# A change to a kernel

A Trainium2 kernel in raw Bass. Each change is traced through the code before it is run; then its result is given, and at the end why.

## The inputs

From the reference program:

~~~python
kernel_name = 'mk_vit_tower_d1_tok_img768_r4_f00210'
~~~

The reference program's inputs, by name, type and shape:

~~~text
x: float32 [16, 3, 64, 64]
L0_tok_W0: float32 [64, 48]
L0_tok_b0: float32 [64]
L0_tok_W1: float32 [64, 192]
L0_tok_b1: float32 [64]
L0_tok_W2: float32 [64, 768]
L0_tok_b2: float32 [64]
L0_tok_Wf: float32 [192, 192]
L0_tok_bf: float32 [192]
L0_tok_idx0: int32 [4096]
L0_tok_idx1: int32 [1024]
L0_tok_idx2: int32 [256]
L0_attn_W_attn: float32 [192, 576]
L0_attn_b_attn: float32 [576]
L0_attn_W_proj: float32 [192, 192]
L0_attn_b_proj: float32 [192]
L0_ffn_weights_in: float32 [21, 192]
L0_ffn_weights_out: float32 [21, 192]
~~~

## The kernel

This version passes the check below. Parts that the changes do not touch are left out, as marked.

~~~python
import concourse.bass as bass
from concourse import mybir
from contextlib import ExitStack
B, CH, IMG = 16, 3, 64
GP, EMB = 16, 64
D = 3 * EMB
S = IMG * IMG // GP
P = 128
TT = S // P
NT = B * TT
H, HS = 12, 16
HALF = D // 2
F0, F1, F2 = CH, 4 * CH, 16 * CH
T1, T2 = S // 4, S // 16
NODES = 21
NP = 32
QD = 4
BLOCKS = 2 * D // P
CHUNKS = (IMG // 2) ** 2 // P
OHRING = 3
NQ = NT // QD
NA, NB = 4 * QD, 6 * QD
KO = 6 * NODES
EPS = 1e-5
PARTS = 3
KQ = 6 * HS
KM = KQ + 2
G = 3
HG = H // G
SU = 9
VRING, RING = 4, 4
REST = D - P
SQ = 32
SCALE = 0.25
LOWEST = -3.0e38
ROUNDS = (slice(2, 3), slice(0, 2))
TERMS = (((0, 1, 2), (3, 4), (5,)), ((0, 3, 5), (1, 4), (2,)))
def after(engine, semaphore, count):
    if count > 0:
        engine.wait_ge(semaphore, count)
class Image:
    def __init__(self, pair, off):
        self.pair, self.off = pair, off
        number = off if isinstance(pair, int) else None
        self.first, self.second, self.late, self.last = number == 0, number == 1, number == B - 2, number == B - 1
    def __add__(self, n):
        return Image(self.pair, self.off + n)
    def __sub__(self, n):
        return Image(self.pair, self.off - n)
    def count(self, per, more=0):
        return self.pair * (2 * per) + (self.off * per + more)
def vit_tower_kernel(nc, x0, x1, x2, ix0, ix2, w0, w1t, w2t, wft, bcol, bf,
                     wa, bqk, bvc, wp, bp, wint, wext, sel, identf, identb, maskv, interp, onesk, ix1r, iota,
                     out):
    fp32, bf16, i32 = mybir.dt.float32, mybir.dt.bfloat16, mybir.dt.int32
    ALU = mybir.AluOpType
    ACT = mybir.ActivationFunctionType
    AX = mybir.AxisListType
    ctx = ExitStack()
    with ctx:
        def sb(name, shape, dt=fp32):
            return ctx.enter_context(nc.sbuf_tensor(name, shape, dt))
        def sem(name):
            return ctx.enter_context(nc.semaphore(name))
        ID = sb("ID", [P, P])
        CARRY = sb("CARRY", [1, 2])
        WARM = sb("WARM", [1, 2])
        IDB = sb("IDB", [P, P], bf16)
        MASKV = sb("MASKV", [P, S], bf16)
        W0S = sb("W0S", [EMB, GP * F0])
        W1S = sb("W1S", [HALF, 2, EMB])
        W2S = sb("W2S", [2 * F2, GP // 2, EMB])
        WFS = sb("WFS", [P, 3, D])
        WQ = sb("WQ", [P, 2, 2 * P])
        WV = sb("WV", [P, 2, P + D])
        WP = sb("WP", [P, 3, D])
        WIN = sb("WIN", [HALF, 2, NP])
        SEL = sb("SEL", [KO, PARTS])
        W6 = sb("W6", [KO, D], bf16)
        BC = sb("BC", [P, 3])
        BFB = sb("BFB", [P, D])
        BQK = sb("BQK", [P, BLOCKS])
        BVC = sb("BVC", [P, 2])
        BP = sb("BP", [P, D])
        BPV = sb("BPV", [P, D])
        I0 = sb("I0", [P, TT * GP], i32)
        I2 = sb("I2", [P, 2], i32)
        C0 = sb("C0", [GP * F0, D])
        HT = sb("HT", [P, NT, D])
        ST = sb("ST", [P, NT, 6])
        MV = sb("MV", [P, NT, 2])
        VE = sb("VE", [P, NT])
        SD = sb("SD", [P, NT])
        RSTD = sb("RSTD", [P, NT])
        NMR = sb("NMR", [P, NT])
        XN = sb("XN", [P, TT, D])
        XNT = sb("XNT", [P, 2, S])
        PART = [sb(f"PART{i}", [P, BLOCKS, S], bf16) for i in range(2 * PARTS)]
        RES = sb("RES", [P, BLOCKS, S])
        QS = [sb(f"QS{i}", [KM, H, S], bf16) for i in range(RING - 1)]
        KS = [sb(f"KS{i}", [KM, H, S], bf16) for i in range(RING - 1)]
        VA = [sb(f"VA{i}", [P, TT, H, 32]) for i in range(VRING)]
        MX = sb("MX", [P, TT, H])
        MP = sb("MP", [P, TT, 2, H], bf16)
        MT = sb("MT", [2 * H, S], bf16)
        OB = sb("OB", [P, G, S // SQ, SQ])
        RC = sb("RC", [P, G, S // SQ])
        ON = sb("ON", [P, (S + P) // SQ, SQ])
        ONT = sb("ONT", [P, S + P])
        H2 = sb("H2", [P, TT, D])
        ST2 = sb("ST2", [P, TT, 6])
        with ExitStack() as early:
            tok = lambda name, shape, dt=fp32: early.enter_context(nc.sbuf_tensor(name, shape, dt))
            G0 = tok("G0", [P, TT, GP * F0, B])
            G1 = tok("G1", [P, GP // 2 * F1, B])
            G2 = tok("G2", [P, 2 * F2, B])
            G1T = tok("G1T", [HALF, 2, B, T1])
            G2T = tok("G2T", [2 * F2, GP // 2, B, T2])
            X1 = tok("X1", [P, CHUNKS, F1 * B])
            IR = tok("IR", [P, GP * T1], i32)
            IOTA = tok("IOTA", [P, CHUNKS])
            OH = [tok(f"OH{i}", [P, GP * T1]) for i in range(OHRING)]
            E1 = tok("E1", [P, B * T1])
            E2 = tok("E2", [P, B * T2])
            Z2 = tok("Z2", [P, 2, D])
            LHB = tok("LHB", [P, TT, P])
            LH = tok("LH", [P, NT, P])
            RH = tok("RH", [P, B, D])
        WEX, WR = H2[0:KO, 0, :], H2[0:KO, 1, :]
        WPART = ON[0:KO, :, :].rearrange("p t d -> p (t d)").bitcast(bf16)[:, 0:PARTS * D].rearrange("p (n d) -> p n d", n=PARTS)
        PT = sb("PT", [P, SU, 512])
        C6 = sb("C6", [P, NT, KO], bf16)
        JUNK = C6[:, :, :].rearrange("p t k -> p (t k)")
        QS.append(sb("QSL", [KM, H, S], bf16))
        KS.append(sb("KSL", [KM, H, S], bf16))
        WIC = sb("WIC", [HALF, 2, NP])
        X2T = [sb(f"X2T{i}", [HALF, 2, QD * P]) for i in range(2)]
        LGT = [sb(f"LGT{i}", [P, P]) for i in range(2)]
        LG = sb("LG", [P, NT, NP])
        GE = sb("GE", [P, NT, NODES])
        GN = sb("GN", [P, NT, NODES, 2])
        SL = sb("SL", [P, NT, NODES])
        RE = sb("RE", [P, NT, 22])
        QQ = sb("QQ", [P, NT, 10])
        CO = sb("CO", [P, NT, 32])
        CR = sb("CR", [P, NB, NODES])
        CF = [sb(f"CF{i}", [NODES, QD * P]) for i in range(2)]
        OC = sb("OC", [P, 2, 2 * D])
        COT = [sb(f"COT{i}", [KO, QD * P], bf16) for i in range(2)]
        BANK = [ctx.enter_context(nc.psum_tensor(f"bank{i}", [P, 512], fp32)) for i in range(8)]
        ld_first = sem("ld_first")
        ht_ps, ht_ok = sem("ht_ps"), sem("ht_ok")
        ld_idx, ld_const, ld_interp, ld_z2 = sem("ld_idx"), sem("ld_const"), sem("ld_interp"), sem("ld_z2")
        g2_in = sem("g2_in")
        pt_ps, lh_ok, lhb_ok, rhc_ok = sem("pt_ps"), sem("lh_ok"), sem("lhb_ok"), sem("rhc_ok")
        ld_w6, ld_late, carry_init = sem("ld_w6"), sem("ld_late"), sem("carry_init")
        ld_row, oh_ok, oh_ps = sem("ld_row"), sem("oh_ok"), sem("oh_ps")
        x1_in = [sem(f"x1_in{i}") for i in range(CHUNKS)]
        g1a_ok, g1d_ok = sem("g1a_ok"), sem("g1d_ok")
        g0_in = [sem(f"g0_in{t}") for t in range(TT)]
        pe_a, pe_d = sem("pe_a"), sem("pe_d")
        act_a, dve_d = sem("act_a"), sem("dve_d")
        va_init = sem("va_init")
        stat, var_ok, sd_ok, rstd_ok, nmr_ok = sem("stat"), sem("var_ok"), sem("sd_ok"), sem("rstd_ok"), sem("nmr_ok")
        xn_ok, xt_ps, xnt_ok, q_ps, p0_ok, r_ok, p1_ok, p2_ok = [
            sem(n) for n in ("xn_ok", "xt_ps", "xnt_ok", "q_ps", "p0_ok", "r_ok", "p1_ok", "p2_ok")]
        stacked = [[sem(f"stacked_{w}{i}") for i in range(2)] for w in "qk"]
        third_ps, v_ps, v_ok = sem("third_ps"), sem("v_ps"), sem("v_ok")
        s_ps, max_ok, mh_ok, mp_ok, mt_ps, mt_ok = [
            sem(n) for n in ("s_ps", "max_ok", "mh_ok", "mp_ok", "mt_ps", "mt_ok")]
        st_ps, exp_ok, av_ps, ot_ok, cut_ok, carried = [sem(n) for n in ("st_ps", "exp_ok", "av_ps", "ot_ok", "cut_ok", "carried")]
        m_in = sem("m_in")
        rc_ok, on_ok, ont_ok, pj_ps, h2_ok = [
            sem(n) for n in ("rc_ok", "on_ok", "ont_ok", "pj_ps", "h2_ok")]
        w6_ok, lgt_ok, lt_ps, ch_ok, cm_ok, cr_ok, c6_ok = [
            sem(n) for n in ("w6_ok", "lgt_ok", "lt_ps", "ch_ok", "cm_ok", "cr_ok", "c6_ok")]
        sum_ps, wic_ok, tree_init, lga_ok, lgd_ok, sl_ok, slc_ok, x2d_ok = [
            sem(n) for n in ("sum_ps", "wic_ok", "tree_init", "lga_ok", "lgd_ok", "sl_ok", "slc_ok", "x2d_ok")]
        gn_ok, pw_ok = sem("gn_ok"), sem("pw_ok")
        oc_ok, op_ok, od_ok = sem("oc_ok"), sem("op_ok"), sem("od_ok")
        st2_ok, mv2_ok = sem("st2_ok"), sem("mv2_ok")
        ld_ones = sem("ld_ones")
        bpv_ps, bpv_ok, hb_ok = sem("bpv_ps"), sem("bpv_ok"), sem("hb_ok")
        x2t_ps, x2t_ok, lg_ps, ge_ok, tree = [
            sem(n) for n in ("x2t_ps", "x2t_ok", "lg_ps", "ge_ok", "tree")]
        co_ok, cot_ps, cot_ok, o_ps = [
            sem(n) for n in ("co_ok", "cot_ps", "cot_ok", "o_ps")]
        out_ok = sem("out_ok")
        N_FIRST, N_CONST, N_LATE = 9, 5, 6
        S_BANK = [0, 1]
        T_BANK = [2, 3]
        O_BANK = [4, 5]
        MA, MB = 6, 7
        W_BANK = [O_BANK[0], O_BANK[0], MA]
        OUT_BANK = [2, 3, 4, 6]
        ROWS_A, ROWS_B, ROWS_AB, ROWS_C = slice(0, NA), slice(NA, NB), slice(0, NB), slice(NB, NT)
        ADDED = ("dve", "pool", "dve", "pool", "dve", "pool", "dve", "dve")
        PAIRS = B // 2
        ORDER = ((0, 0), (0, 1), (0, 2), (0, 3), (1, 0), (0, 4), (0, 5), (0, 6), (0, 7)) + tuple((1, q) for q in range(1, PAIRS))
        HEADS, SECOND, OTHERS = slice(0, 2 * TT), slice(2 * TT, 4 * TT), slice(4 * TT, NT)
        def parts(b):
            return PART[PARTS * (b.off % 2):PARTS * (b.off % 2 + 1)]
        def logit_bank(k):
            return BANK[MB if k % 2 else O_BANK[1]]
        def token_bank(i):
            return BANK[MB if i < 2 * 4 else S_BANK[i % 2]]
        def copied(i):
            return (x2d_ok, i - 9) if 10 <= i < 14 else (x2t_ok, i + 1 if i < 10 else i - 3)
        def evicted(j):
            k = j // 2
            count = 2 * sum(a == ADDED[k] for a in ADDED[:k]) + j % 2 + 1
            return (od_ok, count) if ADDED[k] == "dve" else (oc_ok, count)
        def added(k):
            count = 2 * sum(a == ADDED[k] for a in ADDED[:k + 1])
            return (od_ok, count) if ADDED[k] == "dve" else (op_ok, count)
        block = ctx.enter_context(nc.Block())
        @block.sync
        def _(sp):
            for t, src in ((I2, ix2), (I0, ix0)):
                sp.dma_start(t[:, :], src).then_inc(ld_idx, 16)
            sp.dma_start(IR[:, :], ix1r.rearrange("(a n) -> a n", a=1).broadcast_to([P, GP * T1])).then_inc(ld_row, 16)
            sp.dma_start(IOTA[:, :], iota).then_inc(ld_row, 16)
            for s in range(CHUNKS):
                sp.dma_start(X1[:, s, :], x1[s * P:(s + 1) * P, :]).then_inc(x1_in[s], 16)
            sp.dma_start(LHB[:, :, :].rearrange("k t n -> k (t n)"), interp).then_inc(ld_interp, 16)
            sp.wait_ge(g2_in, 32)
            sp.dma_start(WEX, wext).then_inc(ld_w6, 16)
            sp.dma_start(SEL[:, :], sel).then_inc(ld_w6, 16)
            sp.dma_start(BQK[:, :], bqk).then_inc(ld_const, 16)
            sp.dma_start(WQ[:, 0, :], wa[0:P, 0:2 * P]).then_inc(ld_const, 16)
            sp.dma_start(WQ[REST:P, 1, :], wa[P:D, 0:2 * P]).then_inc(ld_const, 16)
            sp.dma_start(WV[:, 0, :], wa[REST:D, 2 * P:]).then_inc(ld_const, 16)
            sp.dma_start(WV[0:REST, 1, :], wa[0:REST, 2 * P:]).then_inc(ld_const, 16)
            sp.wait_ge(act_a, 6)
            for b in range(B):
                r = (b % 8) * T2
                sp.dma_start(RH[GP * F0:GP * F0 + T2, b, :], Z2[r:r + T2, b // 8, :]).then_inc(ld_z2, 16)
            sp.dma_start(BVC[:, :], bvc).then_inc(ld_late, 16)
            sp.dma_start(BP[:, :], bp.rearrange("(a n) -> a n", a=1).broadcast_to([P, D])).then_inc(ld_late, 16)
            sp.dma_start(WP[:, :, :], wp.rearrange("(k p) n -> p k n", k=3)).then_inc(ld_late, 16)
            sp.dma_start(IDB[:, :], identb).then_inc(ld_late, 16)
            sp.dma_start(WIN[:, :, :], wint.rearrange("(k p) n -> p k n", k=2)).then_inc(ld_late, 16)
            sp.dma_start(MASKV[:, :], maskv).then_inc(ld_late, 16)
            for i in range(RING):
                if i == RING - 1:
                    sp.wait_ge(oh_ps, CHUNKS)
                sp.dma_start(KS[i][KQ:KM, :, :].rearrange("r h s -> r (h s)"), onesk).then_inc(ld_ones, 16)
            def stack(f, w, n):
                sp.wait_ge((p0_ok, p1_ok, p2_ok)[n], f.count(2, 2))
                dst = (QS, KS)[w][f.off % RING]
                for k in TERMS[w][n]:
                    sp.dma_start(dst[HS * k:HS * (k + 1), :, :].rearrange("r h s -> r (h s)"),
                                 parts(f)[n][EMB * w:EMB * (w + 1), :, :].rearrange("p m s -> p (m s)")).then_inc(stacked[w][f.off % 2], 16)
            def maxima(b):
                sp.wait_ge(mt_ok, b.count(1, 1))
                sp.dma_start(QS[b.off % RING][KQ:KM, :, :], MT[:, :]).then_inc(m_in, 16)
            first = Image(0, 0)
            for part in range(PARTS):
                for w in range(2):
                    stack(first, w, part)
            for n in range(B):
                b, f = Image(0, n), Image(0, n + 1)
                if n + 1 < B:
                    if n > 2:
                        sp.wait_ge(st_ps, SU * (n - 2))
                    stack(f, 1, 0)
                    stack(f, 0, 2)
                    stack(f, 0, 1)
                    stack(f, 1, 2)
                    stack(f, 0, 0)
                    stack(f, 1, 1)
                maxima(b)
            for k in range(NQ - 1):
                sp.wait_ge(*added(k))
                sp.dma_start(out[QD * k * P:QD * (k + 1) * P, :].rearrange("(t p) d -> p t d", p=P),
                             HT[:, QD * k:QD * (k + 1), :]).then_inc(out_ok, 16)
            for i in (B - 2, B - 1):
                sp.wait_ge(od_ok, added(NQ - 1)[1] - (B - 1 - i))
                sp.dma_start(out[S * i:S * (i + 1), :].rearrange("(t p) d -> p t d", p=P),
                             HT[:, TT * i:TT * (i + 1), :]).then_inc(out_ok, 16)
            sp.wait_ge(out_ok, 16 * (NQ + 1))
        @block.gpsimd
        def _(pool):
            pool.memset(CARRY[:, :], 0.0).then_inc(carry_init, 1)
            pool.memset(WARM[:, :], 1.0).then_inc(carry_init, 1)
            pool.wait_ge(carry_init, 2)
            pool.wait_ge(ld_idx, 32)
            for j in range(2):
                pool.indirect_dma_start(G2[:, F2 * j:F2 * (j + 1), :].rearrange("p f b -> p (f b)"), None, x2, bass.IndirectOffsetOnAxis(ap=I2[:, j:j + 1], axis=0)).then_inc(g2_in, 16)
            for t in range(TT):
                for g in range(GP):
                    j = t * GP + g
                    pool.indirect_dma_start(G0[:, t, F0 * g:F0 * (g + 1), :].rearrange("p f b -> p (f b)"), None, x0, bass.IndirectOffsetOnAxis(ap=I0[:, j:j + 1], axis=0)).then_inc(g0_in[t], 16)
            def low(b, w):
                pool.wait_ge(p1_ok, b.count(2, w + 1))
                pool.tensor_tensor(parts(b)[2][:, ROUNDS[w], :], RES[:, ROUNDS[w], :], parts(b)[1][:, ROUNDS[w], :], ALU.subtract).then_inc(p2_ok, 1)
            def biased(b):
                pool.wait_ge(xn_ok, b.count(1, 1))
                if b.first:
                    pool.wait_ge(bpv_ok, 1)
                hv = HT[:, TT * b.off:TT * (b.off + 1), :]
                pool.tensor_tensor(hv, hv, BPV[:, :].rearrange("p (a d) -> p a d", a=1).broadcast_to([P, TT, D]), ALU.add).then_inc(hb_ok, 1)
            def causal(b, g, own):
                n = 2 * g + own
                if not (b.first and n == 0):
                    pool.wait_ge(carried, b.count(6, n))
                pool.wait_ge(exp_ok, b.count(SU, 3 * g + 2 + own))
                pool.tensor_tensor(CARRY[:, 1:2], CARRY[:, 0:1], CARRY[:, 0:1], ALU.add).then_inc(carried, 1)
                for r in ([0, 1], [2])[own]:
                    n = 2 if r < 2 else 4
                    e = PT[:, 3 * g + r, :].rearrange("p (h q) -> p h q", h=n)[:, :, 0:P]
                    pool.affine_select(out=e, in_=e, compare_op=ALU.is_ge, fill=0.0, base=0,
                                       pattern=[[0, n], [1, P]], channel_multiplier=-1).then_inc(cut_ok, 1)
            def max_parts(b):
                pool.wait_ge(max_ok, b.count(SU, SU))
                if not b.first:
                    pool.wait_ge(mt_ps, b.off)
                pool.tensor_copy(MP[:, :, 0, :], MX[:, :, :]).then_inc(mh_ok, 1)
                pool.wait_ge(mh_ok, b.count(1, 1))
                pool.tensor_tensor(MP[:, :, 1, :], MX[:, :, :], MP[:, :, 0, :], ALU.subtract).then_inc(mp_ok, 1)
            def normalise(b):
                pool.wait_ge(rc_ok, b.count(1, 1))
                if not b.first:
                    pool.wait_ge(ont_ok, (b - 1).count(1, 1))
                wide = ON[:, 0:S // SQ, :].rearrange("p b (g d) -> p g b d", g=2)
                pool.tensor_tensor(wide, OB[:, 0:2, :, 0:HS], RC[:, 0:2, :].rearrange("p g (b a) -> p g b a", a=1).broadcast_to([P, 2, S // SQ, HS]),
                                   ALU.mult).then_inc(on_ok, 1)
                rest = ON[:, S // SQ:, :].rearrange("p b (t d) -> p t b d", t=TT)
                pool.tensor_tensor(rest, OB[:, 2, :, 0:HS].rearrange("p (t b) d -> p t b d", t=TT),
                                   RC[:, 2, :].rearrange("p (t b a) -> p t b a", t=TT, a=1).broadcast_to([P, TT, P // SQ, HS]), ALU.mult).then_inc(on_ok, 1)
            def step(b):
                f = b + 2
                if not b.first:
                    causal(b - 1, 0, 0)
                    causal(b - 1, 0, 1)
                    causal(b - 1, 1, 0)
                    causal(b - 1, 1, 1)
                    causal(b - 1, 2, 0)
                max_parts(b)
                if not b.first:
                    causal(b - 1, 2, 1)
                if f.off < B:
                    low(f, 0)
                biased(b)
                if not b.first:
                    normalise(b - 1)
                if f.off < B:
                    low(f, 1)
            low(Image(0, 0), 0)
            low(Image(0, 1), 0)
            low(Image(0, 1), 1)
            for n in range(B):
                step(Image(0, n))
            pool.memset(RE[:, :, 0:1], 1.0).then_inc(tree_init, 1)
            pool.memset(CO[:, :, 0:1], 0.0).then_inc(tree_init, 1)
            for g in range(G):
                causal(Image(0, B - 1), g, 0)
                causal(Image(0, B - 1), g, 1)
            pool.wait_ge(rstd_ok, 4)
            pool.wait_ge(lga_ok, 4)
            pool.wait_ge(lgd_ok, 2)
            pool.tensor_tensor(SL[:, ROWS_AB, :], LG[:, ROWS_AB, 0:NODES],
                               RSTD[:, ROWS_AB].rearrange("p (t a) -> p t a", a=1).broadcast_to([P, NB, NODES]), ALU.mult).then_inc(sl_ok, 1)
            normalise(Image(0, B - 1))
            def low_parts(u, rows):
                pool.wait_ge(ch_ok, u)
                pool.tensor_tensor(CR[:, rows, :], CO[:, rows, 0:NODES], C6[:, rows, 0:NODES], ALU.subtract).then_inc(cr_ok, 1)
                pool.wait_ge(cm_ok, u)
                pool.tensor_tensor(C6[:, rows, 5 * NODES:], CR[:, rows, :], C6[:, rows, 3 * NODES:4 * NODES], ALU.subtract).then_inc(c6_ok, 1)
            pool.tensor_scalar(GN[:, ROWS_B, :, 0], LG[:, ROWS_B, 0:NODES], 0.0, None, ALU.is_le).then_inc(gn_ok, 1)
            pool.tensor_scalar(GN[:, ROWS_B, :, 1], LG[:, ROWS_B, 0:NODES], 0.0, None, ALU.is_gt).then_inc(gn_ok, 1)
            pool.wait_ge(gn_ok, 2)
            for i, (lo, hi) in enumerate(((0, 1), (1, 3), (3, 7), (7, 10))):
                after(pool, pw_ok, i)
                pool.tensor_tensor(RE[:, ROWS_B, 2 * lo + 1:2 * hi + 1].rearrange("p t (n c) -> p t n c", c=2),
                                   RE[:, ROWS_B, lo:hi].rearrange("p t (n c) -> p t n c", c=1).broadcast_to([P, NB - NA, hi - lo, 2]),
                                   GN[:, ROWS_B, lo:hi, :], ALU.mult).then_inc(pw_ok, 1)
            low_parts(1, ROWS_A)
            low_parts(2, ROWS_B)
            n = 0
            for k in range(NQ):
                if ADDED[k] == "pool":
                    for j in (2 * k, 2 * k + 1):
                        n += 1
                        pool.wait_ge(oc_ok, n)
                        h = HT[:, 2 * j:2 * j + 2, :].rearrange("p t d -> p (t d)")
                        pool.tensor_tensor(h, OC[:, j % 2, :], h, ALU.add).then_inc(op_ok, 1)
        @block.scalar
        def _(act):
            act.dma_start(ID[:, :], identf).then_inc(ld_first, 16)
            for h in range(2):
                act.dma_start(W2S[h * F2:(h + 1) * F2, :, :],
                             w2t[h * GP // 2 * F2:(h + 1) * GP // 2 * F2, :].rearrange("(g f) e -> f g e", g=GP // 2)).then_inc(ld_first, 16)
            for h in range(2):
                act.dma_start(WFS[h * EMB:(h + 1) * EMB, :, :], wft.rearrange("(l e) o -> e l o", l=3)).then_inc(ld_first, 16)
            act.dma_start(W0S[:, :], w0).then_inc(ld_first, 16)
            act.dma_start(BC[:, :], bcol).then_inc(ld_first, 16)
            act.dma_start(BFB[:, :], bf.rearrange("(a n) -> a n", a=1).broadcast_to([P, D])).then_inc(ld_first, 16)
            act.dma_start(W1S[:, :, :], w1t.rearrange("(g f) e -> f g e", g=2)).then_inc(ld_first, 16)
            act.wait_ge(carry_init, 2)
            nc.scalar.activation(WARM[:, 0:1], WARM[:, 1:2], ACT.Sqrt)
            lh = LH[:, :, :].rearrange("k (b t) n -> k b t n", t=TT)
            def filters(t):
                nc.scalar.copy(lh[:, :, t, :], LHB[:, t, :].rearrange("k (a n) -> k a n", a=1).broadcast_to([P, B, P])).then_inc(lhb_ok, 1)
            act.wait_ge(ld_interp, 16)
            filters(0)
            filters(1)
            act.wait_ge(ld_first, 16 * N_FIRST)
            for q in range(4):
                act.wait_ge(pe_a, q + 1)
                nc.scalar.copy(G2T[:, :, :, :].rearrange("f g b t -> f b g t")[:, 4 * q:4 * q + 4, :, :],
                               BANK[q][0:2 * F2, :].rearrange("f (b g t) -> f b g t", b=4, t=T2)).then_inc(act_a, 1)
            act.wait_ge(pe_a, 5)
            nc.scalar.activation(E2[:, :], BANK[0][:, 0:B * T2], ACT.Identity, bias=BC[:, 2:3]).then_inc(act_a, 1)
            act.wait_ge(pe_a, 6)
            nc.scalar.copy(Z2[:, :, :], BANK[1][:, 0:2 * D].rearrange("p (a d) -> p a d", a=2)).then_inc(act_a, 1)
            act.wait_ge(dve_d, 2)
            nc.scalar.copy(RH[0:GP * F0, :, :], C0[:, :].rearrange("p (a d) -> p a d", a=1).broadcast_to([GP * F0, B, D])).then_inc(rhc_ok, 1)
            def patches_t(t, q):
                act.wait_ge(pt_ps, 4 * t + q + 1)
                nc.scalar.copy(lh[0:GP * F0, 4 * q:4 * q + 4, t, :],
                               BANK[q % 2][0:GP * F0, :].rearrange("k (b n) -> k b n", b=4)).then_inc(lh_ok, 1)
            patches_t(0, 0)
            patches_t(0, 1)
            for j in (1, 3):
                act.wait_ge(oh_ps, CHUNKS)
                nc.scalar.copy(G1[:, 2 * F1 * j:2 * F1 * (j + 1), :].rearrange("p f b -> p (f b)"), BANK[4 + j][:, 0:2 * F1 * B]).then_inc(g1a_ok, 1)
            for n, q in enumerate((1, 3)):
                act.wait_ge(pe_a, 7 + n)
                nc.scalar.copy(G1T[:, :, 4 * q:4 * q + 4, :],
                               BANK[(2, 3, 0, 1)[q]][0:HALF, :].rearrange("p (b g t) -> p g b t", b=4, g=2)).then_inc(act_a, 1)
            for c in range(2):
                act.wait_ge(pe_a, 9 + c)
                nc.scalar.activation(E1[:, c * 512:(c + 1) * 512], BANK[2 + c][:, :], ACT.Identity, bias=BC[:, 1:2]).then_inc(act_a, 1)
            def tokens(t, q):
                n = ORDER.index((t, q))
                act.wait_ge(ht_ps, n + 1)
                nc.scalar.copy(HT[:, :, :].rearrange("p (b t) d -> p b t d", t=TT)[:, 2 * q:2 * q + 2, t, :],
                               BANK[2 + n % 2][:, 0:2 * D].rearrange("p (b d) -> p b d", b=2)).then_inc(ht_ok, 1)
            def deviations(round_, tiles):
                act.wait_ge(var_ok, round_)
                nc.scalar.activation(SD[:, tiles], VE[:, tiles], ACT.Sqrt).then_inc(sd_ok, 1)
            def front(b):
                act.wait_ge(xt_ps, b.count(1, 1))
                nc.scalar.copy(XNT[:, :, :], BANK[O_BANK[1]][:, :].rearrange("p (k s) -> p k s", k=2)).then_inc(xnt_ok, 1)
            def norm(b):
                act.wait_ge(nmr_ok, 2 if b.off < 4 else 3)
                act.wait_ge(xt_ps, b.count(1))
                for t in range(TT):
                    k = TT * b.off + t
                    ins = nc.scalar.activation(XN[:, t, :], HT[:, k, :], ACT.Identity, bias=NMR[:, k:k + 1], scale=RSTD[:, k:k + 1])
                ins.then_inc(xn_ok, 1)
            def values(b):
                act.wait_ge(v_ps, b.count(1, 1))
                if b.first:
                    act.wait_ge(va_init, 2 * VRING)
                if b.off >= VRING:
                    act.wait_ge(av_ps, (b - VRING + 1).count(3))
                nc.scalar.copy(VA[b.off % VRING][:, :, :, 0:HS], BANK[O_BANK[1]][:, 0:2 * D].rearrange("p (t h d) -> p t h d", t=TT, h=H)).then_inc(v_ok, 1)
            def first_part(b, w):
                act.wait_ge((third_ps, q_ps)[w], b.count(1, 1))
                if b.off >= 2 and w == 0:
                    for i in range(2):
                        act.wait_ge(stacked[i][b.off % 2], 6 * 16 * (b.off // 2))
                bank, blocks = (BANK[MB], (0, 1)) if w else (BANK[MA], (2,))
                for n, m in enumerate(blocks):
                    ins = nc.scalar.activation(parts(b)[0][:, m, :], bank[:, n * S:(n + 1) * S], ACT.Identity, bias=BQK[:, m:m + 1])
                ins.then_inc(p0_ok, 1)
            def middle(b, w):
                act.wait_ge(r_ok, b.count(2, w + 1))
                nc.scalar.copy(parts(b)[1][:, ROUNDS[w], :], RES[:, ROUNDS[w], :]).then_inc(p1_ok, 1)
            def exp(b, par, v):
                act.wait_ge(st_ps, b.count(SU, v + 1))
                if not b.first and v % 3 == 0:
                    act.wait_ge(av_ps, (b - 1).count(3, v // 3 + 1))
                nc.scalar.activation(PT[:, v, :], BANK[T_BANK[(SU * par + v) % 2]][:, :], ACT.Exp, scale=SCALE).then_inc(exp_ok, 1)
            def maxima(b):
                act.wait_ge(mt_ps, b.count(1, 1))
                nc.scalar.mul(MT[:, :], BANK[O_BANK[1]][0:2 * H, 0:S // 2].bitcast(bf16), -1.0).then_inc(mt_ok, 1)
            def tokens_t(i):
                act.wait_ge(x2t_ps, i + 1)
                after(act, lg_ps, i // 2 - 1)
                nc.scalar.copy(X2T[i // 2 % 2][:, :, i % 2 * S:(i % 2 + 1) * S], token_bank(i)[0:HALF, :].rearrange("p (c s) -> p c s", c=2)).then_inc(x2t_ok, 1)
            def logits_t(k):
                act.wait_ge(lg_ps, k + 1)
                after(act, lt_ps, k - 1)
                nc.scalar.copy(LGT[k % 2][:, :], logit_bank(k)[:, 0:P]).then_inc(lgt_ok, 1)
            def logits_back(k):
                act.wait_ge(lt_ps, k + 1)
                nc.scalar.copy(LG[:, QD * k:QD * (k + 1), :], logit_bank(k)[:, P:2 * P].rearrange("p (t n) -> p t n", t=QD)).then_inc(lga_ok, 1)
            def step(b, par):
                f, d = b + 2, b - 1
                has_front, has_ahead = f.off < B, f.off + 1 < B
                closing, q = b.off >= B - 2, 2 * (b.off - B + 2)
                if has_ahead:
                    norm(f + 1)
                exp(d, 1 - par, 0)
                exp(d, 1 - par, 1)
                if has_front:
                    values(f)
                if closing:
                    tokens_t(2 * q)
                exp(d, 1 - par, 2)
                exp(d, 1 - par, 3)
                if closing:
                    tokens_t(2 * q + 1)
                exp(d, 1 - par, 4)
                exp(d, 1 - par, 5)
                if has_front:
                    first_part(f, 0)
                if closing:
                    tokens_t(2 * q + 2)
                    logits_t(q)
                exp(d, 1 - par, 6)
                exp(d, 1 - par, 7)
                if has_front:
                    first_part(f, 1)
                if closing:
                    tokens_t(2 * q + 3)
                    logits_back(q)
                exp(d, 1 - par, 8)
                if has_front:
                    middle(f, 0)
                if has_ahead:
                    front(f + 1)
                maxima(b)
                if closing:
                    logits_t(q + 1)
                    logits_back(q + 1)
                if has_front:
                    middle(f, 1)
            first, second = Image(0, 0), Image(0, 1)
            def first_step():
                tokens(1, 5)
                front(Image(0, 2))
                tokens(1, 6)
                norm(Image(0, 3))
                tokens(1, 7)
                values(Image(0, 2))
                first_part(Image(0, 2), 0)
                first_part(Image(0, 2), 1)
                deviations(3, OTHERS)
                middle(Image(0, 2), 0)
                middle(Image(0, 2), 1)
                front(Image(0, 3))
                maxima(first)
            tokens(0, 0)
            patches_t(0, 2)
            tokens(0, 1)
            patches_t(0, 3)
            tokens(0, 2)
            tokens(0, 3)
            patches_t(1, 0)
            tokens(1, 0)
            tokens(0, 4)
            patches_t(1, 1)
            tokens(0, 5)
            deviations(1, HEADS)
            tokens(0, 6)
            front(first)
            patches_t(1, 2)
            act.wait_ge(ld_const, 16 * N_CONST)
            first_part(first, 0)
            first_part(first, 1)
            middle(first, 0)
            middle(first, 1)
            values(first)
            tokens(0, 7)
            tokens(1, 1)
            patches_t(1, 3)
            tokens(1, 2)
            front(second)
            deviations(2, SECOND)
            tokens(1, 3)
            tokens(1, 4)
            first_part(second, 0)
            first_part(second, 1)
            middle(second, 0)
            middle(second, 1)
            values(second)
            first_step()
            for n in range(1, B):
                step(Image(0, n), n % 2)
            last = Image(0, B - 1)
            def gelu(u, rows):
                act.wait_ge(*((sl_ok, 1) if u == 1 else (slc_ok, 1)))
                nc.scalar.activation(GE[:, rows, :], SL[:, rows, :], ACT.Gelu).then_inc(ge_ok, 1)
            def high_parts(rows):
                act.wait_ge(co_ok, 1 if rows.start == 0 else 2)
                n = rows.stop - rows.start
                nc.scalar.copy(C6[:, rows, 0:3 * NODES].rearrange("p t (a n) -> p t a n", a=3),
                               CO[:, rows, 0:NODES].rearrange("p t (a n) -> p t a n", a=1).broadcast_to([P, n, 3, NODES])).then_inc(ch_ok, 1)
            def middle_parts(rows):
                act.wait_ge(cr_ok, 1 if rows.start == 0 else 2)
                n = rows.stop - rows.start
                nc.scalar.copy(C6[:, rows, 3 * NODES:5 * NODES].rearrange("p t (a n) -> p t a n", a=2),
                               CR[:, rows, :].rearrange("p t (a n) -> p t a n", a=1).broadcast_to([P, n, 2, NODES])).then_inc(cm_ok, 1)
            def coefficients_t(k):
                act.wait_ge(cot_ps, k + 1)
                if k >= 2:
                    act.wait_ge(o_ps, 2 * (k - 1))
                if QD * k < NB:
                    nc.scalar.copy(COT[k % 2][:, :], BANK[k % 2][0:KO, 0:QD * P // 2].bitcast(bf16)).then_inc(cot_ok, 1)
                else:
                    nc.scalar.copy(CF[k % 2][:, :], BANK[k % 2][0:NODES, :]).then_inc(cot_ok, 1)
            def output(k):
                for j in (2 * k, 2 * k + 1):
                    act.wait_ge(o_ps, j + 1)
                    n = 2 * sum(a == "pool" for a in ADDED[:k])
                    after(act, op_ok, n + j % 2 - 1)
                    nc.scalar.copy(OC[:, j % 2, :], BANK[OUT_BANK[j % 4]][:, 0:2 * D]).then_inc(oc_ok, 1)
            tokens_t(8)
            tokens_t(9)
            for v in range(5):
# ... lines 615 to 644 left out
        def _(dve):
# ... lines 646 to 648 left out
            dve.wait_ge(ld_row, 32)
            for s in range(CHUNKS):
                after(dve, oh_ps, s - OHRING + 1)
                nc.vector.tensor_scalar(OH[s % OHRING][:, :], IR[:, :], IOTA[:, s:s + 1], None, ALU.is_equal).then_inc(oh_ok, 1)
# ... lines 653 to 667 left out
            for n in range(1, PARTS):
                dve.wait_ge(w6_ok, 4 + n)
                nc.vector.scalar_tensor_tensor(W6[:, :], WPART[:, n, :], SEL[:, n:n + 1], W6[:, :], ALU.mult, ALU.add).then_inc(w6_ok, 1)
            dve.wait_ge(oh_ps, CHUNKS)
            for j in (0, 2):
                nc.vector.tensor_copy(G1[:, 2 * F1 * j:2 * F1 * (j + 1), :].rearrange("p f b -> p (f b)"), BANK[4 + j][:, 0:2 * F1 * B]).then_inc(g1d_ok, 1)
            for n, q in enumerate((0, 2)):
                dve.wait_ge(pe_d, 3 + n)
                nc.vector.tensor_copy(G1T[:, :, 4 * q:4 * q + 4, :],
                                      BANK[(2, 3, 0, 1)[q]][0:HALF, :].rearrange("p (b g t) -> p g b t", b=4, g=2)).then_inc(dve_d, 1)
            def sums(q):
                dve.wait_ge(pe_d, 5 + q)
                nc.vector.tensor_tensor(RH[T1:P, 2 * q:2 * q + 2, :], BANK[4 + q % 4][T1:P, 0:2 * D].rearrange("p (b d) -> p b d", b=2),
                                        BFB[T1:P, :].rearrange("p (a d) -> p a d", a=1).broadcast_to([T1, 2, D]), ALU.add).then_inc(dve_d, 1)
            done = [0]
            def statistics(t, q):
                dve.wait_ge(ht_ok, ORDER.index((t, q)) + 1)
                for b in (2 * q, 2 * q + 1):
                    nc.vector.bn_stats(ST[:, TT * b + t, :], HT[:, TT * b + t, :]).then_inc(stat, 1)
                    done[0] += 1
            def variances(tiles):
                nc.vector.tensor_scalar(VE[:, tiles], MV[:, tiles, 1], EPS, None, ALU.add).then_inc(var_ok, 1)
            def aggregate(tiles):
                dve.wait_ge(stat, done[0])
                for k in range(tiles.start, tiles.stop):
                    nc.vector.bn_aggr(MV[:, k, :], ST[:, k, :]).then_inc(stat, 1)
                    done[0] += 1
                dve.wait_ge(stat, done[0])
                variances(tiles)
            def rstd(round_, tiles):
                dve.wait_ge(sd_ok, round_)
                nc.vector.reciprocal(RSTD[:, tiles], SD[:, tiles]).then_inc(rstd_ok, 1)
                dve.wait_ge(rstd_ok, round_)
                nc.vector.scalar_tensor_tensor(NMR[:, tiles], MV[:, tiles, 0], -1.0, RSTD[:, tiles], ALU.mult, ALU.mult).then_inc(nmr_ok, 1)
            def norm(b):
                dve.wait_ge(nmr_ok, 1 if b.off < 2 else 2)
                if not b.first:
                    dve.wait_ge(xt_ps, b.count(1))
                for t in range(TT):
                    k = TT * b.off + t
                    ins = nc.vector.tensor_scalar(XN[:, t, :], HT[:, k, :], RSTD[:, k:k + 1], NMR[:, k:k + 1], ALU.mult, ALU.add)
                ins.then_inc(xn_ok, 1)
            def row_max(b, par, u):
                dve.wait_ge(s_ps, b.count(SU, u + 1))
                if u == 0 and not b.first:
                    dve.wait_ge(mp_ok, b.off)
                if u == 0 and b.first:
                    dve.wait_ge(ld_late, 16 * N_LATE)
                bank = BANK[S_BANK[(SU * par + u) % 2]]
# ... lines 717 to 735 left out
            def heads_by_token(b, late):
                dve.wait_ge(av_ps, b.count(3, 3 if late else 2))
                if not b.first:
                    dve.wait_ge(on_ok, (b - 1).count(2, 2))
                if late:
                    src, dst = BANK[MA][:, 0:S], OB[:, 2, :, :]
                    nc.vector.transpose(dst.rearrange("p b r -> p (b r)"), src).then_inc(ot_ok, 1)
                else:
                    src, dst = BANK[O_BANK[0]][:, :], OB[:, 0:2, :, :]
                    nc.vector.transpose(dst.rearrange("p g b r -> p (g b r)"), src).then_inc(ot_ok, 1)
            def over_sums(b):
                dve.wait_ge(ot_ok, b.count(2, 2))
                nc.vector.reciprocal(RC[:, :, :], OB[:, :, :, HS]).then_inc(rc_ok, 1)
            def heads_by_row(b):
                dve.wait_ge(on_ok, b.count(2, 2))
                if not b.first:
                    dve.wait_ge(pj_ps, (b - 1).count(1, 1))
                nc.vector.transpose(ONT[:, :], ON[:, :, :].rearrange("p b r -> p (b r)")).then_inc(ont_ok, 1)
            def residual(b):
                dve.wait_ge(pj_ps, b.count(1, 1))
                dve.wait_ge(hb_ok, b.count(1, 1))
                hv = HT[:, TT * b.off:TT * (b.off + 1), :]
                nc.vector.tensor_tensor(hv, BANK[MA][:, 0:2 * D].rearrange("p (t d) -> p t d", t=2), hv, ALU.add).then_inc(h2_ok, 1)
            def residual_statistics(b):
                dve.wait_ge(h2_ok, b.count(1, 1))
                for t in range(TT):
                    nc.vector.bn_stats(ST2[:, t, :], HT[:, TT * b.off + t, :]).then_inc(st2_ok, 1)
                dve.wait_ge(st2_ok, b.count(2, 2))
                for t in range(TT):
                    nc.vector.bn_aggr(MV[:, TT * b.off + t, :], ST2[:, t, :]).then_inc(mv2_ok, 1)
            def centre():
                dve.wait_ge(ld_late, 16 * N_LATE)
                dve.wait_ge(sum_ps, 1)
                nc.vector.scalar_tensor_tensor(WIC[:, :, :], BANK[O_BANK[1]][0:HALF, 0:2 * NP].rearrange("p (c n) -> p c n", c=2), -1.0 / D, WIN[:, :, :],
                                               ALU.mult, ALU.add).then_inc(wic_ok, 1)
# ... lines 771 to 816 left out
            def first_low():
                dve.wait_ge(p1_ok, 2)
                dve.wait_ge(p2_ok, 1)
                nc.vector.tensor_tensor(PART[2][:, ROUNDS[1], :], RES[:, ROUNDS[1], :], PART[1][:, ROUNDS[1], :], ALU.subtract).then_inc(p2_ok, 1)
# ... lines 821 to 860 left out
            def link(ins):
                links[0] += 1
                ins.then_inc(tree, 1)
                dve.wait_ge(tree, links[0])
            def copy_logits(k):
                dve.wait_ge(lt_ps, k + 1)
                nc.vector.tensor_copy(LG[:, QD * k:QD * (k + 1), :], logit_bank(k)[:, P:2 * P].rearrange("p (t n) -> p t n", t=QD)).then_inc(lgd_ok, 1)
            def tokens_t(i):
                dve.wait_ge(x2t_ps, i + 1)
                dve.wait_ge(lg_ps, i // 2 - 1)
                nc.vector.tensor_copy(X2T[i // 2 % 2][:, :, i % 2 * S:(i % 2 + 1) * S], token_bank(i)[0:HALF, :].rearrange("p (c s) -> p c s", c=2)).then_inc(x2d_ok, 1)
            def own_rstd(round_, rows):
                dve.wait_ge(sd_ok, round_)
                nc.vector.reciprocal(RSTD[:, rows], SD[:, rows]).then_inc(rstd_ok, 1)
                dve.wait_ge(rstd_ok, round_)
            def scaled(rows):
                n = rows.stop - rows.start
                nc.vector.tensor_tensor(SL[:, rows, :], LG[:, rows, 0:NODES],
                                        RSTD[:, rows].rearrange("p (t a) -> p t a", a=1).broadcast_to([P, n, NODES]), ALU.mult).then_inc(slc_ok, 1)
            def signs(rows):
                nc.vector.tensor_scalar(GN[:, rows, :, 0], LG[:, rows, 0:NODES], 0.0, None, ALU.is_le).then_inc(tree, 1)
                nc.vector.tensor_scalar(GN[:, rows, :, 1], LG[:, rows, 0:NODES], 0.0, None, ALU.is_gt).then_inc(tree, 1)
                links[0] += 2
                dve.wait_ge(tree, links[0])
            def walk(rows):
                m = rows.stop - rows.start
                for lo, hi in ((0, 1), (1, 3), (3, 7), (7, 10)):
                    n = hi - lo
                    link(nc.vector.tensor_tensor(RE[:, rows, 2 * lo + 1:2 * hi + 1].rearrange("p t (n c) -> p t n c", c=2),
                                                 RE[:, rows, lo:hi].rearrange("p t (n c) -> p t n c", c=1).broadcast_to([P, m, n, 2]),
                                                 GN[:, rows, lo:hi, :], ALU.mult))
                last_reach(rows)
            def last_reach(rows):
                link(nc.vector.reduce_sum(RE[:, rows, 21:22].rearrange("p t a -> p (t a)"), RE[:, rows, 15:20], AX.X))
                link(nc.vector.tensor_scalar(RE[:, rows, 20:21], RE[:, rows, 21:22], -1.0, 6.0, ALU.mult, ALU.add))
# ... lines 896 to 907 left out
            def output(k):
                for j in range(2 * k, 2 * k + 2):
                    dve.wait_ge(o_ps, j + 1)
                    h = HT[:, 2 * j:2 * j + 2, :].rearrange("p t d -> p (t d)")
                    nc.vector.tensor_tensor(h, BANK[OUT_BANK[j % 4]][:, 0:2 * D], h, ALU.add).then_inc(od_ok, 1)
# ... lines 913 to 952 left out
        def _(pe):
            def pick(s):
                pe.wait_ge(x1_in[s], 16)
                pe.wait_ge(oh_ok, s + 1)
                for j in range(GP // 2):
                    ins = nc.tensor.matmul(BANK[4 + j // 2][:, (j % 2) * F1 * B:(j % 2 + 1) * F1 * B], OH[s % OHRING][:, j * P:(j + 1) * P], X1[:, s, :],
                                           start=s == 0 and j % 2 == 0, stop=s == CHUNKS - 1, skip_group_check=True)
                ins.then_inc(oh_ps, 1)
            def second_t(q):
                for j in range(4):
                    ins = nc.tensor.transpose(BANK[q][0:2 * F2, j * P:(j + 1) * P], G2[:, :, 4 * q + j], ID[:, :])
                ins.then_inc(pe_a, 1)
            def first_t(q):
                for j in range(4):
                    ins = nc.tensor.transpose(BANK[(2, 3, 0, 1)[q]][0:HALF, j * P:(j + 1) * P], G1[:, :, 4 * q + j], ID[:, :])
                ins.then_inc((pe_d, pe_a)[q % 2], 1)
            def patches_t(t, q):
                if q == 0:
                    pe.wait_ge(g0_in[t], 16 * GP)
                if t == 0 and q < 2:
                    pe.wait_ge(act_a, 5 + q)
                elif t == 0:
                    pe.wait_ge((dve_d, act_a)[q - 2], (4, 8)[q - 2])
                else:
                    pe.wait_ge(lh_ok, 4 * t + q - 1)
                pe.wait_ge(lhb_ok, 2)
                for j in range(4):
                    ins = nc.tensor.transpose(BANK[q % 2][0:GP * F0, j * P:(j + 1) * P], G0[:, t, :, 4 * q + j], ID[:, :])
                ins.then_inc(pt_ps, 1)
# ... lines 982 to 1034 left out
            def tokens(t, q):
                n = ORDER.index((t, q))
                if n == 0:
                    pe.wait_ge(ld_z2, 16 * B)
                    pe.wait_ge(rhc_ok, 1)
                if n < 2:
                    pe.wait_ge(act_a, 9 + n)
                else:
                    pe.wait_ge(ht_ok, n - 1)
                pe.wait_ge(dve_d, 5 + q)
                pe.wait_ge(lh_ok, 4 * t + q // 2 + 1)
                for j in range(2):
                    b = 2 * q + j
                    ins = nc.tensor.matmul(BANK[2 + n % 2][:, j * D:(j + 1) * D], LH[:, TT * b + t, :], RH[:, b, :], start=True, stop=True)
                ins.then_inc(ht_ps, 1)
# ... lines 1050 to 1060 left out
            def queries_wide(b):
                pe.wait_ge(xnt_ok, b.count(1, 1))
                if not b.first:
                    pe.wait_ge(r_ok, b.count(2))
                for m in range(2):
                    nc.tensor.matmul(BANK[MB][:, m * S:(m + 1) * S], WQ[:, 0, m * P:(m + 1) * P],
                                     XNT[:, 0, :], start=m == 0, stop=False, skip_group_check=True)
            def values_wide(b):
                pe.wait_ge(xnt_ok, b.count(1, 1))
                after(pe, mt_ok, b.off - 2)
                for t in range(TT):
                    nc.tensor.matmul(BANK[O_BANK[1]][:, t * D:(t + 1) * D], XNT[:, 1, t * P:(t + 1) * P], WV[:, 0, P:], start=t == 0, stop=False, skip_group_check=True)
            def third_wide(b):
                if b.off >= 4:
                    pe.wait_ge(ot_ok, (b - 4).count(2, 2))
                nc.tensor.matmul(BANK[MA][:, 0:S], WV[:, 0, 0:P], XNT[:, 1, :], start=True, stop=False, skip_group_check=True)
# ... lines 1077 to 1086 left out
            def project(b):
                pe.wait_ge(ont_ok, b.count(1, 1))
                if b.off + 4 < B:
                    pe.wait_ge(r_ok, (b + 4).count(2, 1))
                for t in range(TT):
                    nc.tensor.matmul(BANK[MA][:, t * D:(t + 1) * D], ONT[:, t * P:(t + 1) * P], WP[:, 0, :], start=t == 0, stop=False, skip_group_check=True)
                for t in range(TT):
                    ins = nc.tensor.matmul(BANK[MA][:, t * D:(t + 1) * D], ONT[:, S:S + P], WP[:, 1 + t, :], start=False, stop=True, skip_group_check=True)
                ins.then_inc(pj_ps, 1)
# ... lines 1096 to 1146 left out
            def weighted(b, par, g):
                pe.wait_ge(cut_ok, b.count(SU, 3 * g + 3))
                if g == 0 and not b.first:
                    pe.wait_ge(ot_ok, (b - 1).count(2, 1))
                if g == 2:
# ... lines 1152 to 1159 left out
                for j in range(4):
                    nc.tensor.matmul(bank[32 * j:32 * j + 32, c:c + S], VA[b.off % VRING][:, 0, 4 * g + j, :],
                                     PT[:, 3 * g + j // 2, (j % 2) * S:(j % 2 + 1) * S], start=True, stop=False, skip_group_check=True)
                for j in range(4):
                    ins = nc.tensor.matmul(bank[32 * j:32 * j + 32, c + P:c + S], VA[b.off % VRING][:, 1, 4 * g + j, :],
                                           PT[:, 3 * g + 2, j * P:(j + 1) * P], start=False, stop=True, skip_group_check=True)
                ins.then_inc(av_ps, 1)
            def centre():
                pe.wait_ge(mt_ok, B - 2)
                for c in range(2):
                    ones = VA[(B - 1) % VRING][0:HALF, 0, 0, HS:HS + 1].broadcast_to([HALF, HALF])
                    for k in range(2):
                        ins = nc.tensor.matmul(BANK[O_BANK[1]][0:HALF, c * NP:(c + 1) * NP], ones, WIN[:, k, :], start=c == 0 and k == 0, stop=k == 1, skip_group_check=True)
                ins.then_inc(sum_ps, 1)
            def tokens_t(i):
# ... lines 1175 to 1189 left out
            def logits(k):
# ... lines 1191 to 1196 left out
                elif k >= 6:
                    pe.wait_ge(lgd_ok, k - 5)
                if k % 2 == 0 and k and k <= 4:
                    pe.wait_ge(mt_ok, B - 2 + k // 2)
                for c in range(2):
# ... lines 1202 to 1205 left out
            def logits_back(k):
                pe.wait_ge(lgt_ok, k + 1)
                nc.tensor.transpose(logit_bank(k)[:, P:2 * P], LGT[k % 2][:, :], ID[:, :]).then_inc(lt_ps, 1)
# ... lines 1209 to 1289 left out
            def heads(b):
                queries_wide(b)
                third_wide(b)
                values_wide(b)
                narrow(b)
# ... lines 1295 to 1406 left out
def _interp(length):
    import numpy as np
    pos = np.clip((np.arange(S, dtype=np.float32) + np.float32(0.5)) * np.float32(length / S) - np.float32(0.5), 0, length - 1)
    lo = np.floor(pos).astype(np.int32)
    hi = np.minimum(lo + 1, length - 1)
    w = (pos - lo).astype(np.float32)
    m = np.zeros((length, S), np.float32)
    np.add.at(m, (lo, np.arange(S)), np.float32(1) - w)
    np.add.at(m, (hi, np.arange(S)), w)
    return m
def kernel(x, L0_tok_W0, L0_tok_b0, L0_tok_W1, L0_tok_b1, L0_tok_W2, L0_tok_b2, L0_tok_Wf, L0_tok_bf,
# ... lines 1418 to 1423 left out
    def patches(p):
        h = IMG // p
        t = x.reshape(B, CH, h, p, h, p).transpose(2, 4, 3, 5, 1, 0)
        return t.reshape(h * h, B * p * p * CH)
    def by_width(a):
        n = a.ndim - 1
        by = a.reshape(a.shape[:-1] + (2, H // BLOCKS, BLOCKS, HS))
        return by.transpose(*range(n), n + 2, n, n + 3, n + 1).reshape(a.shape)
    def by_lane(a, n):
        h = a.reshape((G, HG, HS) + a.shape[1:])
        rows = np.zeros((HG, 2, HS) + a.shape[1:], np.float32)
        if n == 0:
            rows[:, 0], rows[:, 1] = h[0], h[1]
        else:
            rows[:, n - 1] = h[2]
        return rows.reshape((P,) + a.shape[1:])
# ... lines 1440 to 1446 left out
    arrays = {
        "x0": patches(1), "x1": patches(2), "x2": patches(4),
        "ix0": i0.reshape(TT, P, GP).transpose(1, 0, 2).reshape(P, TT * GP),
        "ix2": i2.reshape(T2, 2, GP // 2).transpose(2, 0, 1).reshape(P, 2),
# ... lines 1451 to 1463 left out
        "ix1r": i1.reshape(T1, 2, GP // 2).transpose(2, 1, 0).reshape(GP * T1),
        "iota": np.arange(CHUNKS * P, dtype=np.float32).reshape(CHUNKS, P).T,
    }
    arrays = {n: np.ascontiguousarray(a) for n, a in arrays.items()}
    nc = bacc.Bacc("TRN2", target_bir_lowering=False, num_devices=1)
    args = [nc.dram_tensor(n, a.shape, mybir.dt.from_np(a.dtype), kind="ExternalInput").ap() for n, a in arrays.items()]
    out = nc.dram_tensor("out", (B * S, D), mybir.dt.float32, kind="ExternalOutput").ap()
# ... lines 1471 to 1474 left out
~~~

## The check

Each version is built for the chip and then run in the instruction-level simulator with its race detector on. The run must end, and the outputs must be finite and agree with the reference within bounds. A version can fail by a data race, a semaphore race, a deadlock, NaN or inf, wrong values, a read of memory that it has not written, or a refusal by the build. The simulator fills memory that was never written with NaN and refuses most reads of bytes that still belong to an earlier tile.

## Change 1, to the kernel above

~~~diff
--- before.py
+++ after.py
@@ -152,6 +152,8 @@
         ht_ps, ht_ok = sem("ht_ps"), sem("ht_ok")
         ld_idx, ld_const, ld_interp, ld_z2 = sem("ld_idx"), sem("ld_const"), sem("ld_interp"), sem("ld_z2")
         g2_in = sem("g2_in")
+        busy_in = sem("busy_in")
+        spare = nc.dram_tensor("spare", (9 * CHUNKS * P, 2 * P), fp32, kind="Internal").ap()
         pt_ps, lh_ok, lhb_ok, rhc_ok = sem("pt_ps"), sem("lh_ok"), sem("lhb_ok"), sem("rhc_ok")
         ld_w6, ld_late, carry_init = sem("ld_w6"), sem("ld_late"), sem("carry_init")
         ld_row, oh_ok, oh_ps = sem("ld_row"), sem("oh_ok"), sem("oh_ps")
@@ -402,18 +404,23 @@
             lh = LH[:, :, :].rearrange("k (b t) n -> k b t n", t=TT)
             def filters(t):
                 nc.scalar.copy(lh[:, :, t, :], LHB[:, t, :].rearrange("k (a n) -> k a n", a=1).broadcast_to([P, B, P])).then_inc(lhb_ok, 1)
+            def busy(n):
+                for i in range(3 * n, 3 * n + 3):
+                    act.dma_start(spare[i * CHUNKS * P:(i + 1) * CHUNKS * P, 0:F1 * B], x1).then_inc(busy_in, 16)
             act.wait_ge(ld_interp, 16)
-            filters(0)
-            filters(1)
+            busy(0)
             act.wait_ge(ld_first, 16 * N_FIRST)
             for q in range(4):
                 act.wait_ge(pe_a, q + 1)
                 nc.scalar.copy(G2T[:, :, :, :].rearrange("f g b t -> f b g t")[:, 4 * q:4 * q + 4, :, :],
                                BANK[q][0:2 * F2, :].rearrange("f (b g t) -> f b g t", b=4, t=T2)).then_inc(act_a, 1)
+            filters(0)
             act.wait_ge(pe_a, 5)
             nc.scalar.activation(E2[:, :], BANK[0][:, 0:B * T2], ACT.Identity, bias=BC[:, 2:3]).then_inc(act_a, 1)
             act.wait_ge(pe_a, 6)
             nc.scalar.copy(Z2[:, :, :], BANK[1][:, 0:2 * D].rearrange("p (a d) -> p a d", a=2)).then_inc(act_a, 1)
+            busy(1)
+            filters(1)
             act.wait_ge(dve_d, 2)
             nc.scalar.copy(RH[0:GP * F0, :, :], C0[:, :].rearrange("p (a d) -> p a d", a=1).broadcast_to([GP * F0, B, D])).then_inc(rhc_ok, 1)
             def patches_t(t, q):
@@ -432,6 +439,7 @@
             for c in range(2):
                 act.wait_ge(pe_a, 9 + c)
                 nc.scalar.activation(E1[:, c * 512:(c + 1) * 512], BANK[2 + c][:, :], ACT.Identity, bias=BC[:, 1:2]).then_inc(act_a, 1)
+            busy(2)
             def tokens(t, q):
                 n = ORDER.index((t, q))
                 act.wait_ge(ht_ps, n + 1)
@@ -471,6 +479,8 @@
                 nc.scalar.copy(parts(b)[1][:, ROUNDS[w], :], RES[:, ROUNDS[w], :]).then_inc(p1_ok, 1)
             def exp(b, par, v):
                 act.wait_ge(st_ps, b.count(SU, v + 1))
+                if b.first and v == 0:
+                    act.wait_ge(busy_in, 16 * 3 * 3)
                 if not b.first and v % 3 == 0:
                     act.wait_ge(av_ps, (b - 1).count(3, v // 3 + 1))
                 nc.scalar.activation(PT[:, v, :], BANK[T_BANK[(SU * par + v) % 2]][:, :], ACT.Exp, scale=SCALE).then_inc(exp_ok, 1)
~~~

### Trace

1. The diff, in order.
   - Hunk 1 adds semaphore `busy_in` and the Internal DRAM tensor `spare`.
   - Hunk 2 adds `busy(n)`, three DMAs on the Activation queue from `x1` to `spare`. It replaces the early `filters(0)`, `filters(1)` with `busy(0)`, puts `filters(0)` after the four `G2T` copies, and puts `busy(1)` and `filters(1)` after the `Z2` copy. These touch `LH`, `LHB`, `lhb_ok`.
   - Hunk 3 adds `busy(2)` after the `E1` activations.
   - Hunk 4 makes `exp` of image 0, v 0, wait for `busy_in` at `16 * 3 * 3`.

2. Shapes of the new DMAs. `CHUNKS = (64//2)**2 // 128 = 8`, so `CHUNKS * P = 1024`. `patches(2)` gives 32·32 = 1024 rows by 16·2·2·3 = 192 columns, and `F1 * B = 12·16 = 192`. `spare` is 9216 by 256. For i = 0 the rows are 0:1024, for i = 4 they are 4096:5120, and for i = 8 they are 8192:9216, the last row exactly. Columns 0:192 fit in 256, and both sides are fp32, so no cast is asked of a hardware queue. With 1024 rows over 16 engines each gets some 64 runs, far below the 65,535 descriptors that the Trainium skill's DMA page allows.

3. Do the nine copies collide with anything? Their destinations are disjoint row blocks, and no printed line reads `spare`. Their source `x1` is only read, by sync's `X1[:, s, :]` loads as well, and two reads do not conflict. Nothing here depends on one copy completing before another.

4. Can `busy_in` be met by a partial set? Calls with n = 0, 1, 2 cover i = 0..2, 3..5, 6..8, so the total is 9·16 = 144. The only wait is for 144. The DMA page warns that a shared semaphore can fill early from a later transfer, which hurts intermediate thresholds; the full total needs every increment. In `step(Image(0, 1), 1)`, `d = b - 1` is off 0 with `first` true, so `exp(d, 0, 0)` meets the new wait. All nine issues precede it in the Activation stream, and no DMA depends on work behind that wait. It terminates.

5. Semaphore supply: the declarations add up to about 109, plus one, against the 256 on the core, of which some are reserved. Named tensors in SBUF do not grow.

6. What do the moved filters read and write? `filters(t)` reads `LHB[:, t, :]`, written by the sync DMA with `ld_interp`. `act.wait_ge(ld_interp, 16)` still comes first on that engine. The destination is all 128 partitions of `lh[:, :, t, :]`. Later, `patches_t` overwrites rows `0:GP * F0` = 0:48 of the same tensor. Is this write-after-write ordered by completion? The printed PE `patches_t` has `pe.wait_ge(lhb_ok, 2)` before the transposes that raise `pt_ps`, and Activation waits for `pt_ps` before its row 0:48 copy. With only two increments, 2 means both filters finished. That chain holds at t = 0, q = 0 and at every later trip.

7. Who reads rows 48:128 of `LH`? `tokens` on PE waits `lh_ok` at 1 or more, which follows from `pt_ps`, hence from `lhb_ok` 2. The moved write is complete before the first read.

8. Does the later reading of `LHB` meet reused bytes? Relative to the early region: G0, G1, G2 end at 18432; G1T 26624; G2T 34816; X1 40960; IR 45056; IOTA 45088; OH 57376; E1 61472; E2 62496; Z2 64032; `LHB` 65056; `LH` 81440. The late set runs PT 18432, C6 26496, QSL 32640, KSL 38784, WIC 39040, X2T 47232, LGT 48256, LG 52352, GE 55040, GN 60416, SL 63104, RE 65920. Thus `LHB` lies under `RE`, whose first printed write is pool's memset after all sixteen steps, long after work that needed `lhb_ok`. The early `onesk` write to `KS[3]` covers only 32640:38784, over X1 and G2T, not `LHB`.

9. Can the moves deadlock? PE's first `patches_t` needs `lhb_ok` 2. `filters(1)` now stands behind `act.wait_ge(pe_a, 5)` and `act.wait_ge(pe_a, 6)`. A cycle would need PE to reach `patches_t(0, 0)` before its sixth `pe_a` increment. `patches_t(0, 1)` waits `act_a` 6, which needs `pe_a` 6, so that increment certainly precedes the second call. Its place against `patches_t(0, 0)` is in left-out lines and is not settled by print. `filters(1)` precedes the `dve_d` 2 wait, so that wait adds no cycle.

10. `filters(0)` between the fourth `G2T` copy and `pe_a` 5 only needs `ld_interp`; the copies' `act_a` 4 already releases PE. `busy(1)` and `busy(2)` contain no wait. The added copies shift time, and the printed orders are by semaphore.

11. Weighing: no printed line shows a fault. The riskiest access is the late full-partition write of `LH` by `filters(1)`, closed by `pe.wait_ge(lhb_ok, 2)` ahead of `pt_ps`. The remaining doubt is a hang through the unseen PE order of step 9. The expected outcome is a pass.

Verdict before the run: it passes the check (chance of passing: 86 in 100).

### Result

The version passed the check. It also gave the right result on a Trainium2 chip.

## Why change 1 passed

A near version failed with a data race:

~~~text
RaceCondition: Single-core race (core 0)
WRITE(PT) without proper synchronization with prior op WRITE(G0) that updates g0_in0 to 16, but this WRITE only waited on g0_in0 >= 0. Both are SDMA packets (numbered per (queue, engine) ring, over the whole run, in the order their producers registered them): prior is packets on SWDGE queue 0 (qPoolDynamic) engines 0,1,2,3,4,5,6,7,8,9,10,11,12,13,14,15 (#2 on engine 0); current is packets on HWDGE queue of Activation (qActDynamicHW) engines 0,1,2,3,4,5,6,7,8,9,10,11,12,13,14,15 (#9 on engine 0): different DMA queues, and nothing but a waited semaphore orders packets across queues. Remedy: wait [cut]
[cut]
~~~

From that version to this one:

~~~diff
--- before.py
+++ after.py
@@ -154,4 +154,5 @@
         g2_in = sem("g2_in")
         busy_in = sem("busy_in")
+        spare = nc.dram_tensor("spare", (9 * CHUNKS * P, 2 * P), fp32, kind="Internal").ap()
         pt_ps, lh_ok, lhb_ok, rhc_ok = sem("pt_ps"), sem("lh_ok"), sem("lhb_ok"), sem("rhc_ok")
         ld_w6, ld_late, carry_init = sem("ld_w6"), sem("ld_late"), sem("carry_init")
@@ -405,9 +406,6 @@
                 nc.scalar.copy(lh[:, :, t, :], LHB[:, t, :].rearrange("k (a n) -> k a n", a=1).broadcast_to([P, B, P])).then_inc(lhb_ok, 1)
             def busy(n):
-                if n > 0:
-                    act.wait_ge(busy_in, 16 * 3 * n)
-                for i in range(3):
-                    act.dma_start(PT[:, 3 * i:3 * i + 3, :].rearrange("p u (s f) -> p (u s f)", s=1).rearrange("p (s f) -> p s f", f=F1 * B),
-                                  x1.rearrange("(s p) f -> p s f", p=P)).then_inc(busy_in, 16)
+                for i in range(3 * n, 3 * n + 3):
+                    act.dma_start(spare[i * CHUNKS * P:(i + 1) * CHUNKS * P, 0:F1 * B], x1).then_inc(busy_in, 16)
             act.wait_ge(ld_interp, 16)
             busy(0)
~~~

The easiest thing to break was the destination of the new copies. In the near version `busy` wrote `PT[:, 3 * i:3 * i + 3, :]`. `PT` is declared after the `early` block closes and takes 9·512·4 = 18432 bytes per partition. These are the bytes of `G0`, `G1` and `G2` (3·6144). Pool's indirect DMAs fill `G0`, and Activation had waited on neither `g0_in` semaphore, directly or through PE, when it issued the first of the copies in `busy(0)`. The message says so: the `PT` write "only waited on g0_in0 >= 0", against a prior write of `G0` on a different DMA queue. It does not name the `busy` call.

This version writes `spare[i * CHUNKS * P:(i + 1) * CHUNKS * P, 0:F1 * B]`. `for i in range(3 * n, 3 * n + 3)` gives nine disjoint blocks of 1024 rows. No printed line reads `spare`, and `x1` is only read, so the copies need no order among themselves.

The real work that moved is `filters`. PE's `pe.wait_ge(lhb_ok, 2)` stands before the transposes that raise `pt_ps`, and Activation's copy into rows 0:48 of `LH` waits for `pt_ps`. Both filters are therefore complete first.

The deciding rule, from the message and the DMA page, is that only a waited semaphore orders DMAs on different queues. Private bytes remove the need for that order.

The trace in hindsight. The forecast was right. Step 3 decided the copies, with disjoint blocks that nothing reads, and step 6 decided the moved filters through `pe.wait_ge(lhb_ok, 2)`. Recounted: 109 semaphores plus one, 9216 rows, 9·16 = 144, and `LHB` at 64032 to 65056 inside `RE` at 63104 to 65920. Step 8 lists the overlays but does not point out that `PT` covers `G0`, the hazard the near version met. Step 9 rested on left-out PE lines: `filters(1)` waits for `pe_a` 6, and `patches_t(0, 0)` needs `lhb_ok` 2. The completed run settles that PE reaches its sixth `pe_a` increment before that wait blocks it.

To carry over. When DMAs are added early in a kernel whose later tensors reuse the bytes of closed ones, work out whose bytes the destination covers and whether the issuing engine has waited for their last writers and readers. For work moved down an engine's stream, check that the waits now ahead of it do not depend on its own semaphore.
